# A change to a kernel

A Trainium2 kernel in raw Bass. Each change is traced through the code before it is run; then its result is given, and at the end why.

## The inputs

The reference program's inputs, by name, type and shape:

~~~text
x: float32 [4, 2048, 512]
ctx_2048: float32 [4, 77, 1024]
mask_BxS2_if0: int32 [4, 77]
L0_xattn_W_in: float32 [512, 512]
L0_xattn_b_in: float32 [512]
L0_xattn_g_res: float32 [512]
L0_xattn_g_init: float32 [1024]
L0_ffn_clip_x: float32 [1]
L0_ffn_clip_down: float32 [1]
L0_ffn_w_gate: float32 [1408, 512]
L0_ffn_w_up: float32 [1408, 512]
L0_ffn_w_down: float32 [512, 1408]
~~~

## The kernel

This version passes the check below. Parts that the changes do not touch are left out, as marked.

~~~python
import math
from contextlib import ExitStack
import numpy as np
import concourse.bass as bass
from concourse import mybir
F32 = mybir.dt.float32
F16 = mybir.dt.float16
BF16 = mybir.dt.bfloat16
I32 = mybir.dt.int32
ALU = mybir.AluOpType
ACT = mybir.ActivationFunctionType
AX = mybir.AxisListType
P = 128
BATCH, SEQ, D = 4, 2048, 512
DG = 1024
NP = 77
INNER = 1408
TILES = BATCH * SEQ // P
GT = 4
GROUPS = TILES // GT
GTOK = GT * P
KC = D // P
IC = INNER // P
PAIRS = GROUPS // 2
PT = 2 * GT
PARTS = ((0, 4), (4, 8), (8, IC))
LN_EPS, RMS_EPS, EPSILON = 1e-5, 1e-5, 1e-3
QMAX = 127.0
MAGIC = 1.5 * 2.0 ** 23
# ... lines 30 to 33 left out
def at_least(eng, sem, value):
    if not isinstance(value, int) or value > 0:
        eng.wait_ge(sem, value)
def build(nc, x_in, ctx_in, lens_in, w_in, b_in, g_res, g_init, clip_x, clip_down, w_gate, w_up, w_down, out):
    x_v = x_in.rearrange("b s d -> (b s) d").rearrange("(g p j) d -> g p (j d)", g=GROUPS, p=P)
    out_v = out.rearrange("b s d -> (b s) d").rearrange("(g p j) d -> g p (j d)", g=GROUPS, p=P)
    h_dram = nc.dram_tensor("h_spill", [GROUPS, P, IC * GTOK], F32).ap()
    es = ExitStack()
    with es:
# ... lines 43 to 46 left out
        xs = sb("xs", [P, TILES * D], F32)
        x2 = xs[:, :].rearrange("p (t d) -> p t d", d=D)
        wgu = sb("wgu", [P, 2 * KC * INNER], BF16)
        wguT = wgu[:, :].rearrange("p (w k i) -> p w k i", w=2, k=KC)
        wd = sb("wd", [P, IC * D], BF16)
        wdT = wd[:, :].rearrange("p (c e) -> p c e", c=IC)
        work = sb("work", [P, 44032 // 4], F32)
        id32 = sb("id32", [P, P], F32)
        id16 = sb("id16", [P, P], BF16)
        magic = sb("magic", [P, 1], F32)
        minus_one = sb("minus_one", [P, 1], F32)
        def view(lo, n_bytes, dt):
            return work[:, lo // 4:(lo + n_bytes) // 4].bitcast(dt)
        whi = view(0, 4096, F16).rearrange("p (k e) -> p k e", k=KC)
        wlo = view(4096, 4096, F16).rearrange("p (k e) -> p k e", k=KC)
        hot = view(8192, 16384, F16)[0:NP, :].rearrange("q (g p j) -> q g p j", g=GROUPS, j=GT)
        hot_b = view(8192, 16384, F16)[0:NP, :].rearrange("q (b t) -> q b t", b=BATCH)
        tabhi = view(24576, 4096, F16)[0:NP, :].rearrange("q (b e) -> q b e", b=BATCH)
        tablo = view(28672, 4096, F16)[0:NP, :].rearrange("q (b e) -> q b e", b=BATCH)
        xn = view(32768, 4096, F32).rearrange("p (s d) -> p s d", s=2)
        hiT = view(36864, 2048, F16).rearrange("p (s k n) -> p s k n", s=2, k=KC)
        loT = view(38912, 2048, F16).rearrange("p (s k n) -> p s k n", s=2, k=KC)
        h2 = view(0, 22528, F32).rearrange("p (c n) -> p c n", c=IC)
        xqT = view(22528, 8192, BF16).rearrange("p (s k n) -> p s k n", s=2, k=KC)
        v2 = view(30720, 4096, F32).rearrange("p (j d) -> p j d", j=2)
# ... lines 72 to 77 stand in the diff
        def scratch(lo, n_bytes, dt):
            return xs[:, lo // 4:(lo + n_bytes) // 4].bitcast(dt)
        w_raw = scratch(32768, 8192, F32).rearrange("p (c d) -> p c d", c=KC)
        squares = scratch(32768, 4096, F32)[0:NP, :]
        ctx_s = scratch(40960, 16384, F32)[0:NP, :].rearrange("q (b d) -> q b d", b=BATCH)
        wp = scratch(57344, 8192, F32).rearrange("p (k e) -> p k e", k=KC)
        dep = scratch(65536, 8192, F32)[0:NP, :].rearrange("q (b e) -> q b e", b=BATCH)
        iota_t = scratch(73728, 4096, F16)[0:NP, :]
        ge = scratch(77824, 8192, F16)[0:NP, :].rearrange("q (s t) -> q s t", s=2)
        cnt = scratch(86016, 8192, F16)[0:NP, :].rearrange("q (s t) -> q s t", s=2)
        pos = scratch(94208, 4 * (BATCH + BATCH * NP), F32)[0:NP, :]
        neg = scratch(95744, 4 * (BATCH + BATCH * NP), F32)[0:NP, :]
        b_row = scratch(98304, 2048, F32)[0:NP, :]
        gi_row = scratch(100352, 2048, F32)[0:NP, :]
        lmat = scratch(102400, 512, F32)[0:NP, 0:NP]
        lmat_r = scratch(102912, 4 * BATCH * NP, F32)[0:NP, :].rearrange("q (b p) -> q b p", b=BATCH)
        tri = scratch(104448, 512, F32)[0:NP, 0:NP]
        low = scratch(104960, 512, F32)[0:NP, 0:NP]
        ones16 = scratch(105472, 256, F16)[0:NP, 0:NP]
        raw_dn = scratch(106496, 4 * INNER, F32)
        raw_gu = scratch(114688, 8192, F32).rearrange("p (u d) -> p u d", u=4)
# ... lines 99 to 102 left out
        nm2 = small("nm2", TILES)
        ssq = small("ssq", TILES)
        msq = small("msq", TILES)
        r2 = small("r2", TILES)
        bq = small("bq", TILES)
        EARLY = TILES - PT
# ... lines 109 to 112 left out
        wscale = small("wscale", 2 * IC + KC)
        wsc = wscale[:, 0:2 * IC].rearrange("p (w c) -> p w c", w=2)
        winv = small("winv", 5)
        bound = small("bound", 2)
        sgu = small("sgu", 2 * IC)
        hm = small("hm", 2 * IC)
        hrun = small("hrun", 2 * IC)
# ... lines 120 to 141 left out
        bank = [es.enter_context(nc.psum_tensor(f"bank{i}", [P, 512], F32)) for i in range(8)]
        psT, psO, psSq = bank[0:2], bank[2:4], bank[4:6]
        psG, psU, psX = bank[0:2], bank[2:4], bank[4:6]
# ... lines 145 to 164 left out
        (xvar_ready, xstd_done, first_ready, first_scaled, first_rounded, first_done, xinv_ready, sgu_ready,
         xmax_ready, xroot_done, xscale_ready, v_done, rnd_done, xq_done, xq_turned,
         xqT_done, gate_done, up_done, silu_done, h_done, hmax_done, hrun_done, hscale_ready) = [sem(n) for n in (
            "xvar_ready xstd_done first_ready first_scaled first_rounded first_done xinv_ready sgu_ready "
            "xmax_ready xroot_done xscale_ready v_done rnd_done xq_done xq_turned "
            "xqT_done gate_done up_done silu_done h_done hmax_done hrun_done hscale_ready").split()]
        h_stored = [sem(f"h_stored{p}") for p in range(3)]
        h_loaded = [[sem(f"h_loaded{b}{p}") for p in range(3)] for b in range(2)]
        (hs_first, hr_first, hq_first, hs_done, hr_done, hq_done, part_used, y_summed, y_scaled, y_added,
         y_added_dve) = [sem(n) for n in (
            "hs_first hr_first hq_first hs_done hr_done hq_done part_used y_summed y_scaled y_added "
# ... lines 176 to 178 left out
        class At:
            def __init__(self, i):
                self.i = i
                self.static = isinstance(i, int)
            def tile(self, off):
                return PT * self.i + off
            def group(self, off):
                return 2 * self.i + off
            def chunk(self, off):
                return 2 * IC * self.i + off
            def col(self, off):
                t = self.tile(off)
                return slice(t, t + 1) if self.static else bass.ds(t, 1)
            def batch(self, off):
                return self.tile(off) // (SEQ // P)
            def loads(self, n):
                return self.i + (n + 1) // 2
            def has(self, off, unit, total):
                return not self.static or 0 <= unit * self.i + off < total
        def gu_chunks(at):
            return 2 if not at.static else max(0, min(2, IC - 2 * at.i))
        def gu_before(at):
            return 2 if not at.static else (gu_chunks(At(at.i - 1)) if at.i else 0)
        def gu_count(at):
            return 4 * at.i if not at.static else min(4 * at.i, 2 * IC)
        def has_dn(at):
            return not at.static or at.i < KC
        def dn_before(at):
            return not at.static or 1 <= at.i <= KC
        def weight_pairs(eng, body):
            body(At(0))
            with eng.Fori(1, KC) as i:
                body(At(i))
            for i in range(KC, PAIRS):
                body(At(i))
        CHUNKS = SEQ // 512
        PIECES = [(b, c) for b in range(BATCH) for c in (*range(CHUNKS), "recurrence")]
        for b, place in ((1, 11), (BATCH - 1, 17)):
            PIECES.remove((b, "recurrence"))
            PIECES.insert(place, (b, "recurrence"))
# ... lines 219 to 236 stand in the diff
        def _(sp):
            with nc.allow_non_contiguous_dma(reason="a few hundred numbers"):
                sp.dma_start(lens_i[0:NP, :], lens_in.rearrange("b q -> q b")).then_inc(lens_loaded, 16)
                sp.dma_start(w_raw, w_in.rearrange("(c p) d -> p c d", p=P)).then_inc(win_loaded, 16)
                sp.dma_start(gcol[:, :], g_res.rearrange("(k p) -> p k", p=P)).then_inc(gcol_loaded, 16)
            def load_x(at, h):
                at_least(sp, x_loaded[h], 16 * at.i)
                sp.dma_start(xs[:, bass.ds(at.group(h) * (GT * D), GT * D)],
                             x_v[at.group(h), :, :]).then_inc(x_loaded[h], 16)
            load_x(At(0), 0)
            load_x(At(0), 1)
            w_gu = [w.rearrange("(c p) d -> c p d", p=P) for w in (w_gate, w_up)]
            w_dn = w_down.rearrange("(c p) i -> c p i", p=P)
            def load_pair(at):
                n = gu_chunks(at)
                if n:
                    at_least(sp, gu_nat_ready, gu_count(at))
                    for w in range(2):
                        rows = w_gu[w][bass.ds(2 * at.i, n), :, :].rearrange("c p d -> p c d")
                        sp.dma_start(raw_gu[:, w * n:(w + 1) * n, :], rows).then_inc(gu_loaded, 16)
                if at.static and at.i == 6:
                    sp.wait_ge(gu_nat_ready, 2 * IC)
                load_x(At(at.i + 1), 0)
                if has_dn(at):
                    at_least(sp, dn_nat_ready, at.i)
                    sp.dma_start(raw_dn, w_dn[at.i, :, :]).then_inc(dn_loaded, 16)
                if at.static and at.i == 5:
                    sp.wait_ge(dn_nat_ready, KC)
                if at.static and at.i == 6:
                    sp.wait_ge(gu_turned, IC + 1)
                    sp.wait_ge(dn_turned, 2 * KC)
                load_x(At(at.i + 1), 1)
            load_pair(At(0))
            sp.wait_ge(scratch_free, 1)
            with sp.Fori(1, KC) as i:
                load_pair(At(i))
# ... lines 273 to 302 stand in the diff
                if by_dve(at, off, GT - 1):
                    sp.wait_ge(y_added, 4 * GROUPS - 6)
# ... lines 305 to 315 stand in the diff
                sp.dma_start(out_v[end, :, lo:lo + n], xs[:, end * GT * D + lo:end * GT * D + lo + n]
                             ).then_inc(stored[1], 16)
            sp.wait_ge(stored[0], 16 * PAIRS)
            sp.wait_ge(stored[1], 16 * PAIRS + 16)
        @block.gpsimd
        def _(pool):
            nc.gpsimd.memset(tri, 1.0).then_inc(pool_step, 1)
            nc.gpsimd.memset(id32[:, :], 0.0).then_inc(pool_step, 1)
            pool.wait_ge(pool_step, 2)
            nc.gpsimd.affine_select(out=low, in_=tri, compare_op=ALU.is_gt, fill=0.0, base=0,
                                    pattern=[[-1, NP]], channel_multiplier=1).then_inc(pool_step, 1)
            nc.gpsimd.affine_select(out=id32[:, :], in_=id32[:, :], compare_op=ALU.not_equal, fill=1.0, base=0,
                                    pattern=[[-1, P]], channel_multiplier=1).then_inc(id_made, 1)
            pool.wait_ge(pool_step, 3)
            nc.gpsimd.affine_select(out=tri, in_=tri, compare_op=ALU.is_ge, fill=0.0, base=0,
                                    pattern=[[1, NP]], channel_multiplier=-1).then_inc(tri_made, 1)
            nc.gpsimd.memset(ones16, 1.0).then_inc(pool_step, 1)
            nc.gpsimd.memset(lmat, 0.0).then_inc(pool_step, 1)
            nc.gpsimd.iota(pcol[:, :], [[0, 1]], base=0, channel_multiplier=1,
                           allow_small_or_imprecise_dtypes=True).then_inc(pool_step, 1)
            nc.gpsimd.iota(iota_t, [[1, SEQ]], base=0, channel_multiplier=0,
# ... lines 337 to 349 left out
            nc.gpsimd.memset(hrun[:, :], 0.0).then_inc(lmat_made, 1)
            def reduce(n, one, every):
                pool.wait_ge(to_reduce, n)
                nc.gpsimd.partition_all_reduce(s(every), s(one), P, bass.bass_isa.ReduceOp.max).then_inc(reduced, 1)
            reduce(1, "wtop", "wtop_all")
            def integers(at):
                for u in range(2 * gu_chunks(at)):
                    pool.wait_ge(gu_shifted, gu_count(at) + u + 1)
                    if u == 0:
                        at_least(pool, gu_turned, 2 * at.i)
                    nc.gpsimd.tensor_tensor(nat_gu[:, u, :], raw_gu[:, u, :], magic[:, 0:1].to_broadcast([P, D]),
                                            ALU.subtract).then_inc(gu_nat_ready, 1)
                if has_dn(at):
                    pool.wait_ge(dn_shifted, at.i + 1)
                    at_least(pool, dn_turned, 2 * at.i)
                    nc.gpsimd.tensor_tensor(nat_dn, raw_dn, magic[:, 0:1].to_broadcast([P, INNER]), ALU.subtract
                                            ).then_inc(dn_nat_ready, 1)
            weight_pairs(pool, integers)
            reduce(2, "xsq", "xsq_all")
            reduce(3, "hmax", "hmax_all")
            def add_y(at):
# ... lines 371 to 377 stand in the diff
        @block.tensor
        def _(pe):
            pe.wait_ge(tri_made, 1)
            pe.wait_ge(lens_ready, 1)
            nc.tensor.matmul(bank[4][0:NP, 0:BATCH], tri, lens_f[0:NP, :], start=True, stop=True)
            for b in range(BATCH):
                last = nc.tensor.matmul(bank[4][0:NP, BATCH + b * NP:BATCH + (b + 1) * NP],
                                        lens_f[0:NP, b:b + 1].to_broadcast([NP, NP]), tri, start=True, stop=True)
            last.then_inc(ends_done, 1)
            pe.wait_ge(win_loaded, 16)
            for k in range(KC):
                for c in range(KC):
                    last = nc.tensor.transpose(bank[k][:, c * P:(c + 1) * P], w_raw[:, c, k * P:(k + 1) * P],
                                               id32[:, :])
                last.then_inc(w_turned, 1)
            def piece(b, c):
                n = PIECES.index((b, c))
                ps = bank[6 + n % 2][0:NP, :]
                if n >= 2:
                    b2, c2 = PIECES[n - 2]
                    if c2 == "recurrence":
# ... lines 399 to 411 left out
            def turn(at, off):
                pe.wait_ge(xn_done, at.tile(off + 1))
                at_least(pe, lo_done, at.tile(off - 1))
# ... lines 415 to 418 left out
            def product(at, off):
# ... lines 420 to 422 left out
                at_least(pe, x2_done, at.tile(off - 1))
                for k in range(KC):
                    nc.tensor.matmul(ps, hiT[:, z, k, :], whi[:, k, :], start=(k == 0), stop=False)
                    if at.static and at.i == 0 and off == 0:
                        pe.wait_ge(wlo_done, k + 1)
                    nc.tensor.matmul(ps, hiT[:, z, k, :], wlo[:, k, :], start=False, stop=False)
                if at.static and at.i == 0 and off == 0:
                    pe.wait_ge(tablo_done, 1)
                one_hot = hot[:, at.group(off // GT), :, off % GT]
# ... lines 432 to 449 left out
            def turn_dn(at, z):
# ... lines 451 to 454 left out
                for c in range(8 * z, min(8 * z + 8, IC)):
                    last = nc.tensor.transpose(ps[:, c - 8 * z, :], nat_dn[:, c * P:(c + 1) * P], id16[:, :])
                last.then_inc(dn_turned, 1)
            def phase1(at):
                for m in range(PT):
# ... lines 460 to 464 left out
                    if at.has(m + 1, PT, TILES):
                        turn(at, m + 1)
                    product(at, m)
                    if at.static and at.i == 0:
# ... lines 469 to 472 left out
            turn(At(0), 0)
            weight_pairs(pe, phase1)
            pe.wait_ge(lo_done, TILES)
            for z in range(2):
                pe.wait_ge(weights_taken[z], (IC + 1) // 2 + KC)
            for j in range(GT):
                pe.wait_ge(xn_done, TILES + j + 1)
# ... lines 480 to 482 left out
            def turn_xq(at, goff, jj):
                n = 2 * at.group(goff - 1) + jj
                pe.wait_ge(xq_done, n + 1)
                at_least(pe, xqT_done, n - 1)
# ... lines 487 to 491 left out
            def phase2(at):
                for h in range(2):
                    first = at.static and at.group(h) == 0
                    if not first:
                        pe.wait_ge(xqT_done, 2 * at.group(h - 1) + 2)
                    for c in range(IC):
                        n = h * IC + c
                        at_least(pe, silu_done, at.chunk(n - 1))
# ... lines 500 to 505 left out
                        at_least(pe, h_done, at.chunk(n - 1))
                        for k in range(KC):
                            last = nc.tensor.matmul(psU[n % 2][:, :], wguT[:, 1, k, c * P:(c + 1) * P], xqT[:, h, k, :],
                                                    start=(k == 0), stop=(k == KC - 1))
                        last.then_inc(up_done, 1)
                        if c in (4, 7) and at.has(h + 1, 2, GROUPS):
                            turn_xq(at, h + 1, (4, 7).index(c))
            pairs(pe, phase2)
            for c in range(KC):
                k = 2 * IC + c
# ... lines 516 to 518 left out
            def phase3(at):
                for h in range(2):
                    if at.static and at.i == 0 and h == 1:
                        pe.wait_ge(sdrow_taken, 1)
                    at_least(pe, y_scaled, at.tile(GT * (h - 1)))
                    for p, (c0, c1) in enumerate(PARTS):
                        for lo, hi in pieces_h(at, h, p):
                            if hi < c1:
                                pe.wait_ge(hq_first, hi)
                            else:
                                pe.wait_ge(hq_done, 3 * at.group(h) + p + 1)
                            for j in range(GT):
                                for c in range(lo, hi):
                                    last = nc.tensor.matmul(bank[4 * h + j][:, :], hq[:, c, j * P:(j + 1) * P],
                                                            wdT[:, c, :], start=(c == 0), stop=(c == IC - 1))
                                if hi == IC:
# ... lines 535 to 537 left out
            pairs(pe, phase3)
        @block.scalar
        def _(act):
# ... lines 541 to 569 left out
            def normalise(at, off):
                if off % GT == 0:
                    act.wait_ge(norm_ready, at.group(off // GT) + 1)
                at_least(act, turned, at.tile(off - 1))
# ... lines 574 to 577 left out
            def high(at, off):
                act.wait_ge(turned, at.tile(off + 1))
                at_least(act, mm_done, at.tile(off - 1))
                z = off % 2
                nc.scalar.copy(hiT[:, z].rearrange("p k n -> p (k n)"), psT[z][:, :]).then_inc(hi_done, 1)
            def squares2(at, off):
                act.wait_ge(mean_done, at.tile(off + 1))
                at_least(act, max_done, at.tile(off - 1))
# ... lines 586 to 588 left out
            def root(at, goff):
                z = goff % 2
                act.wait_ge(var_ready, at.group(goff) + 1)
# ... lines 592 to 602 left out
            def take_gu(at, w):
# ... lines 604 to 606 left out
                to = wguT[:, w, :, bass.ds((at.i - 1) * (2 * P), n * P)].rearrange("p k (c i) -> p k c i", c=n)
                nc.scalar.copy(to, ps[:, :, 0:n, :]).then_inc(weights_taken[w], 1)
            def take_dn(at, z):
                act.wait_ge(dn_turned, 2 * at.i - 1 + z)
                ps = bank[6 + z][:, :].bitcast(BF16).rearrange("p (c e) -> p c e", e=P)
                c0, c1 = 8 * z, min(8 * z + 8, IC)
                nc.scalar.copy(wdT[:, c0:c1, bass.ds((at.i - 1) * P, P)], ps[:, 0:c1 - c0, :]).then_inc(weights_taken[z], 1)
            def phase1(at):
                for m in range(PT):
                    if at.has(m + 1, PT, TILES):
                        high(at, m + 1)
                    if m % GT == 1 and at.has(m // GT + 1, 2, GROUPS):
                        root(at, m // GT + 1)
                    if at.has(m + 2, PT, TILES):
# ... lines 621 to 630 left out
                    if at.static and at.i == 0:
                        setup_part(m)
                    if at.static and at.i == PAIRS - 1:
# ... lines 634 to 638 left out
                    if at.has(m - 2, PT, TILES):
                        squares2(at, m - 2)
            def normalise_first(j):
                if j == 0:
                    act.wait_ge(first_ready, 1)
                act.wait_ge(turned, TILES + j - 1)
# ... lines 645 to 666 left out
            root(At(0), 0)
            act.wait_ge(w_scale_ready, 1)
            for k in range(KC):
                nc.scalar.activation(whi[:, k, :], wp[:, k, :], ACT.Copy, scale=s("w_up")).then_inc(whi_done, 1)
                if k == 0:
                    normalise(At(0), 0)
            normalise(At(0), 1)
            high(At(0), 0)
# ... lines 675 to 677 left out
            squares2(At(PAIRS), -2)
            squares2(At(PAIRS), -1)
# ... lines 680 to 685 left out
            act.wait_ge(turned, TILES + GT)
# ... lines 687 to 693 left out
            def scale_x(at, goff, j):
                if at.static and at.group(goff) == 1 and j == 0:
                    act.wait_ge(first_rounded, KC)
                    act.wait_ge(xscale_ready, 1)
                at_least(act, rnd_done, 2 * at.group(goff - 1) + j // 2)
                off = GT * goff + j
                nc.scalar.activation(v2[:, j % 2, :], x2[:, at.tile(off), :], ACT.Identity, scale=r2[:, at.col(off)],
                                     bias=bq[:, at.col(off)]).then_inc(v_done, 1)
            def take_xqT(at, goff, jj):
                act.wait_ge(xq_turned, 2 * at.group(goff - 1) + jj + 1)
                ps = psX[jj][:, :].bitcast(BF16).rearrange("p (j k n) -> p j k n", j=2, k=KC)
                to = xqT[:, goff % 2, :, 2 * jj * P:2 * (jj + 1) * P].rearrange("p k (j n) -> p j k n", j=2)
                nc.scalar.copy(to, ps).then_inc(xqT_done, 1)
            def phase2(at):
                for h in range(2):
                    for c in range(IC):
                        n = h * IC + c
                        act.wait_ge(gate_done, at.chunk(n + 1))
                        at_least(act, h_done, at.chunk(n - 1))
                        nc.scalar.activation(sil[:, n % 2, :], psG[n % 2][:, :], ACT.Silu, scale=sgu[:, c:c + 1]
                                             ).then_inc(silu_done, 1)
                        if at.has(h + 1, 2, GROUPS):
                            if c in (0, 1, 3, 4):
                                scale_x(at, h + 1, (0, 1, 3, 4).index(c))
                            if c in (6, 9):
                                take_xqT(at, h + 1, (6, 9).index(c))
            pairs(act, phase2)
# ... lines 721 to 730 stand in the diff
                for h in range(2):
                    if at.has(h + 1, 2, GROUPS):
                        scale_h(at, h + 1)
            scale_h(At(0), 0)
            pairs(act, phase3)
        @block.vector
        def _(dve):
            steps = [0]
            def link(ins):
                steps[0] += 1
                ins.then_inc(dve_step, 1)
                dve.wait_ge(dve_step, steps[0])
            nc.vector.memset(magic[:, :], MAGIC).then_inc(dve_step, 1)
            nc.vector.memset(minus_one[:, :], -1.0).then_inc(dve_step, 1)
            steps[0] += 2
            dve.wait_ge(lens_loaded, 16)
            nc.vector.tensor_copy(lens_f[0:NP, :], lens_i[0:NP, :]).then_inc(lens_ready, 1)
            dve.wait_ge(ends_done, 1)
            link(nc.vector.tensor_scalar(pos, bank[4][0:NP, 0:BATCH + BATCH * NP], 1.0, None, ALU.subtract))
            link(nc.vector.tensor_scalar(neg, pos, 0.0, float(SEQ), ALU.is_lt, ALU.mult))
            link(nc.vector.tensor_tensor(pos, pos, neg, ALU.add))
            link(nc.vector.tensor_scalar(neg, pos, 0.0, 2.0 ** 20, ALU.is_lt, ALU.mult))
            link(nc.vector.tensor_tensor(pos, pos, neg, ALU.add))
            for b in range(BATCH):
                at_b = BATCH + b * NP
                last = nc.vector.scalar_tensor_tensor(neg[:, at_b:at_b + NP], pos[:, at_b:at_b + NP], pos[:, b:b + 1],
                                                      low, ALU.is_equal, ALU.mult)
            link(last)
            link(nc.vector.tensor_reduce(first[0:NP, :], neg[:, BATCH:].rearrange("q (b r) -> q b r", b=BATCH),
                                         AX.X, ALU.max))
            link(nc.vector.tensor_scalar(first[0:NP, :], first[0:NP, :], 0.0, None, ALU.is_equal))
            def reached(b):
                if b >= 2:
                    dve.wait_ge(counted, CHUNKS * (b - 1))
                nc.vector.tensor_scalar(ge[:, b % 2, :], iota_t, pos[:, b:b + 1], first[0:NP, b:b + 1],
                                        ALU.is_ge, ALU.mult).then_inc(ge_ready, 1)
# ... lines 767 to 769 left out
            for k in range(KC):
                dve.wait_ge(w_turned, k + 1)
                nc.vector.tensor_scalar(wp[:, k, :], bank[k][:, :], gcol[:, k:k + 1], None, ALU.mult).then_inc(w_taken, 1)
            dve.wait_ge(cols_loaded, 32)
            nc.vector.tensor_reduce(bound[:, 0:1], gi_col[:, :], AX.X, ALU.max, apply_absolute_value=True).then_inc(
                dve_step, 1)
            nc.vector.tensor_reduce(bound[:, 1:2], b_col[:, :], AX.X, ALU.max, apply_absolute_value=True).then_inc(
# ... lines 777 to 779 left out
            link(nc.vector.tensor_reduce(s("wtop"), wp, AX.XY, ALU.max, apply_absolute_value=True))
            link(nc.vector.scalar_tensor_tensor(bound[:, 0:1], bound[:, 0:1], 1.01 * math.sqrt(DG), bound[:, 1:2],
                                                ALU.mult, ALU.add))
            link(nc.vector.scalar_tensor_tensor(s("wtop"), bound[:, 0:1], 1.0 / X_UP, s("wtop"), ALU.mult, ALU.max))
            nc.vector.tensor_scalar(s("wtop"), s("wtop"), 1e-30, None, ALU.max).then_inc(to_reduce, 1)
            def var_ctx(b0, b1):
                dve.wait_ge(act_step, b1)
                nc.vector.tensor_scalar(css[0:NP, BATCH + b0:BATCH + b1], css[0:NP, b0:b1], 1.0 / DG, RMS_EPS,
                                        ALU.mult, ALU.add).then_inc(ctx_var, 1)
            def norm_ctx(b0, b1):
# ... lines 790 to 792 left out
                for b in range(b0, b1):
                    k = 2 * BATCH + b
                    last = nc.vector.tensor_scalar(lmat_r[:, b, :], lmat, css[0:NP, k:k + 1], None, ALU.mult)
                last.then_inc(ctx_normed, 1)
            def one_hot(b):
                dve.wait_ge(cnt_taken, CHUNKS * (b + 1))
                nc.vector.tensor_scalar(hot_b[:, b, :], cnt[:, b % 2, :], pcol[0:NP, :], HOT,
                                        ALU.is_equal, ALU.mult).then_inc(hot_done, 1)
            def table(b):
# ... lines 802 to 804 left out
                nc.vector.tensor_tensor(dep[:, b, :], bank[6 + PIECES.index((b, "recurrence")) % 2][0:NP, :], gi_row,
                                        ALU.mult).then_inc(dep_taken, 1)
                dve.wait_ge(dep_taken, b + 1)
                nc.vector.tensor_tensor(dep[:, b, :], dep[:, b, :], b_row, ALU.add).then_inc(dep_ready, 1)
            def low_tab(b):
                dve.wait_ge(tabhi_done, b + 1)
                nc.vector.scalar_tensor_tensor(tablo[:, b, :], dep[:, b, :], s("tab_up")[0:NP, :], tabhi[:, b, :],
                                               ALU.mult, ALU.subtract).then_inc(tablo_done, 1)
            def bn(at, off):
                if off % GT == 0:
                    dve.wait_ge(x_loaded[off // GT % 2], 16 * at.loads(off // GT + 1))
                nc.vector.bn_stats(stv[:, off // GT % 2, off % GT, :], x2[:, at.tile(off), :]).then_inc(stats_done, 1)
            def gather(at, goff):
# ... lines 818 to 821 left out
                nc.vector.tensor_scalar(vv[:, GT * z:GT * z + GT], mvv[:, z, :, 1], (1.0 + RMS_EPS) / X_UP ** 2,
                                        LN_EPS * RMS_EPS / X_UP ** 2, ALU.mult, ALU.add).then_inc(var_ready, 1)
            def inverse(at, goff):
                z = goff % 2
                c = slice(GT * z, GT * z + GT)
                dve.wait_ge(std_ready, at.group(goff) + 1)
                nc.vector.reciprocal(rr[:, c], vv[:, c]).then_inc(rr_done, 1)
                dve.wait_ge(rr_done, at.group(goff) + 1)
                nc.vector.scalar_tensor_tensor(nm[:, c], mvv[:, z, :, 0], -1.0, rr[:, c], ALU.mult, ALU.mult
                                               ).then_inc(norm_ready, 1)
            def low_part(at, off):
                z = off % 2
                dve.wait_ge(hi_done, at.tile(off + 1))
                at_least(dve, mm_done, at.tile(off - 1))
                nc.vector.tensor_tensor(loT[:, z].rearrange("p k n -> p (k n)"), psT[z][:, :],
                                        hiT[:, z].rearrange("p k n -> p (k n)"), ALU.subtract).then_inc(lo_done, 1)
            def residual(at, off):
                dve.wait_ge(mm_done, at.tile(off + 1))
                t = at.tile(off)
                nc.vector.scalar_tensor_tensor(x2[:, t, :], psO[off % 2][:, :], s("down"), x2[:, t, :], ALU.mult,
                                               ALU.add, accum_out=sum2[:, off % PT:off % PT + 1]).then_inc(x2_done, 1)
            def mean(at, off):
                dve.wait_ge(x2_done, at.tile(off + 1))
                nc.vector.tensor_scalar(nm2[:, at.col(off)], sum2[:, off % PT:off % PT + 1], -1.0 / D, None, ALU.mult
                                        ).then_inc(mean_done, 1)
            def largest(at, off):
                dve.wait_ge(sq_done, at.tile(off + 1))
                nc.vector.tensor_reduce(msq[:, at.col(off)], psSq[off % 2][:, :], AX.X, ALU.max).then_inc(max_done, 1)
            def max_dn(at):
                dve.wait_ge(dn_loaded, 16 * at.i + 16)
                nc.vector.tensor_reduce(wmax[:, 4:5], raw_dn, AX.X, ALU.max, apply_absolute_value=True
                                        ).then_inc(dn_max_done, 1)
            def scale_dn(at):
                dve.wait_ge(dn_max_done, at.i + 1)
                k = 2 * IC + at.i
                col = slice(k, k + 1) if at.static else bass.ds(k, 1)
                nc.vector.tensor_scalar(wmax[:, 4:5], wmax[:, 4:5], 1.0 / QMAX, None, ALU.mult).then_inc(dn_scale_done, 1)
                dve.wait_ge(dn_scale_done, at.i + 1)
                at_least(dve, dn_shifted, at.i)
                nc.vector.reciprocal(winv[:, 4:5], wmax[:, 4:5]).then_inc(dn_inv_ready, 1)
                nc.vector.tensor_copy(wscale[:, col], wmax[:, 4:5])
            def max_gu(at, u):
                if u == 0:
                    dve.wait_ge(gu_loaded, 32 * at.i + 32)
                nc.vector.tensor_reduce(wmax[:, u:u + 1], raw_gu[:, u, :], AX.X, ALU.max, apply_absolute_value=True
                                        ).then_inc(gu_max_done, 1)
            def scale_gu(at):
                n = gu_chunks(at)
                dve.wait_ge(gu_max_done, gu_count(at) + 2 * n)
                nc.vector.tensor_scalar(wmax[:, 0:2 * n], wmax[:, 0:2 * n], 1.0 / QMAX, None, ALU.mult
                                        ).then_inc(gu_scale_done, 1)
                dve.wait_ge(gu_scale_done, at.i + 1)
                at_least(dve, gu_shifted, gu_count(at))
# ... lines 875 to 877 left out
            def phase1(at):
                for m in range(PT):
                    if at.has(m + 1, PT, TILES):
                        low_part(at, m + 1)
                    if at.has(m - 1, PT, TILES):
                        residual(at, m - 1)
                    goff, j = (m + 1) // GT + 1, 2 * ((m + 1) % GT)
                    group_next = m % GT in (0, GT - 1) and at.has(goff, 2, GROUPS)
                    if group_next:
                        bn(at, GT * goff + j)
                    if at.has(m - 1, PT, TILES):
# ... lines 889 to 893 left out
                    if m % GT == 1 and at.has(m // GT + 1, 2, GROUPS):
                        inverse(at, m // GT + 1)
                    if at.has(m - 3, PT, TILES):
# ... lines 897 to 908 left out
                    if at.static and at.i == 0:
                        setup_part(m)
                    if at.static and at.i == PAIRS - 1 and m == 2:
                        dve.wait_ge(sq_done, EARLY)
                        nc.vector.tensor_scalar(t64[:, 0:EARLY], ssq[:, 0:EARLY], 1.0 / D, LN_EPS, ALU.mult, ALU.add
                                                ).then_inc(xvar_ready, 1)
                    if at.static and at.i == PAIRS - 1 and m == 4:
                        early_norms()
            def newton(root, square, tmp):
                link(nc.vector.reciprocal(tmp, root))
                link(nc.vector.tensor_tensor(tmp, tmp, square, ALU.mult))
                link(nc.vector.tensor_tensor(tmp, tmp, root, ALU.add))
                link(nc.vector.tensor_scalar(root, tmp, 0.5, None, ALU.mult))
            def early_norms():
# ... lines 923 to 925 left out
                link(nc.vector.tensor_tensor(tmp64[:, e], tmp64[:, e], msq[:, e], ALU.mult))
                link(nc.vector.tensor_reduce(xpart[:, 0:1], tmp64[:, e], AX.X, ALU.max))
# ... lines 928 to 930 left out
                nc.vector.tensor_tensor(bq[:, 0:GT], nm2[:, 0:GT], r2[:, 0:GT], ALU.mult).then_inc(first_ready, 1)
            def setup_part(m):
# ... lines 933 to 950 left out
                if m == 7:
# ... lines 952 to 956 left out
                    nc.vector.tensor_scalar(s("sigx", 2), s("sigx", 2), 1.0 / QMAX, None, ALU.mult).then_inc(
                        scratch_free, 1)
            for j in range(GT):
                bn(At(0), j)
# ... lines 961 to 964 left out
            gather(At(0), 0)
            dve.wait_ge(reduced, 1)
            link(nc.vector.reciprocal(s("inv_m"), s("wtop_all")))
            nc.vector.tensor_scalar(s("w_up"), s("inv_m"), W_TOP, None, ALU.mult).then_inc(w_scale_ready, 1)
            nc.vector.tensor_scalar(s("down"), s("wtop_all"), 1.0 / (X_UP * W_TOP), None, ALU.mult)
            nc.vector.tensor_scalar(s("tab_up"), s("inv_m"), TAB_TOP, None, ALU.mult).then_inc(w_scale_ready, 1)
            inverse(At(0), 0)
# ... lines 972 to 974 left out
            for k in range(KC):
                dve.wait_ge(whi_done, k + 1)
                nc.vector.scalar_tensor_tensor(wlo[:, k, :], wp[:, k, :], s("w_up"), whi[:, k, :], ALU.mult,
                                               ALU.subtract).then_inc(wlo_done, 1)
            low_part(At(0), 0)
            low_tab(0)
            reached(1)
            bn(At(0), GT)
            bn(At(0), GT + 1)
            weight_pairs(dve, phase1)
            end = At(PAIRS)
            residual(end, -1)
            mean(end, -1)
            largest(end, -3)
            largest(end, -2)
            late = slice(EARLY, TILES)
            dve.wait_ge(sq_done, TILES)
            nc.vector.tensor_scalar(t64[:, late], ssq[:, late], 1.0 / D, LN_EPS, ALU.mult, ALU.add).then_inc(xvar_ready, 1)
            dve.wait_ge(xvar_ready, 2)
            link(nc.vector.reciprocal(tmp64[:, late], t64[:, late]))
            largest(end, -1)
            dve.wait_ge(max_done, TILES)
            link(nc.vector.tensor_tensor(xpart[:, 1:], tmp64[:, late], msq[:, late], ALU.mult))
            nc.vector.tensor_reduce(s("xsq"), xpart[:, :], AX.X, ALU.max).then_inc(to_reduce, 1)
# ... lines 999 to 1004 left out
            newton(s("xmax"), s("xsq_all"), s("tmp"))
            link(nc.vector.tensor_tensor(s("xscale"), s("xmax"), s("sigx"), ALU.mult))
            nc.vector.reciprocal(s("xinv"), s("xscale")).then_inc(xinv_ready, 1)
            nc.vector.tensor_scalar(sgu[:, :], wscale[:, 0:2 * IC], s("xscale"), None, ALU.mult).then_inc(sgu_ready, 1)
            dve.wait_ge(xinv_ready, 1)
            link(nc.vector.tensor_scalar(r2[:, :], r2[:, :], s("xinv"), None, ALU.mult))
            nc.vector.tensor_tensor(bq[:, :], nm2[:, :], r2[:, :], ALU.mult).then_inc(xscale_ready, 1)
            for k in range(KC):
                dve.wait_ge(first_scaled, k + 1)
                nc.vector.tensor_scalar(xqT[:, 0, k, :], v2[:, k % 2, :], MAGIC, QMAX, ALU.subtract, ALU.min
                                        ).then_inc(first_rounded, 1)
                dve.wait_ge(first_rounded, k + 1)
                nc.vector.tensor_scalar(xqT[:, 0, k, :], xqT[:, 0, k, :], -QMAX - 1.0, None, ALU.max
                                        ).then_inc(first_done, 1)
            def round_x(at, goff, jj):
                n = 2 * at.group(goff - 1) + jj
                dve.wait_ge(v_done, 2 * n + 2)
                at_least(dve, xq_turned, n - 1)
                part = xq[:, 2 * jj:2 * jj + 2, :]
                nc.vector.tensor_scalar(part, v2, MAGIC, MAGIC, ALU.add, ALU.subtract).then_inc(rnd_done, 1)
                dve.wait_ge(rnd_done, n + 1)
# ... lines 1026 to 1044 stand in the diff
                            largest_h(at, n - 1)
                largest_h(at, 2 * IC - 1)
                dve.wait_ge(hmax_done, at.chunk(2 * IC))
                nc.vector.tensor_tensor(hrun[:, :], hrun[:, :], hm[:, :], ALU.max).then_inc(hrun_done, 1)
            pairs(dve, phase2)
            dve.wait_ge(hrun_done, PAIRS)
            nc.vector.tensor_reduce(s("hmax"), hrun[:, :], AX.X, ALU.max).then_inc(to_reduce, 1)
            dve.wait_ge(reduced, 3)
            link(nc.vector.tensor_tensor(s("hscale"), s("hmax_all"), s("sigd"), ALU.mult))
            nc.vector.reciprocal(s("hinv"), s("hscale")).then_inc(hscale_ready, 1)
            def round_h(at, h):
                for p, (c0, c1) in enumerate(PARTS):
                    n = 3 * at.group(h) + p
                    if p < 2:
                        at_least(dve, part_used, 2 * at.group(h - 1) + p + 1)
                    else:
                        at_least(dve, y_summed, at.tile(GT * h))
                    for lo, hi in pieces_h(at, h, p):
                        if hi < c1:
# ... lines 1064 to 1077 stand in the diff
                for j in range(GT):
                    dve.wait_ge(y_summed, at.tile(GT * off + j + 1))
                    if by_dve(at, off - 1, j):
                        dve.wait_ge(y_added_dve, j - 1)
                    else:
                        at_least(dve, y_added, at.tile(GT * (off - 1) + j + 1))
                    nc.vector.scalar_tensor_tensor(ys[:, j, :], bank[4 * (off % 2) + j][:, :], s("hscale"),
# ... lines 1085 to 1091 stand in the diff
                    if at.has(h - 1, 2, GROUPS):
                        scale_y(at, h - 1)
                    if at.has(h + 1, 2, GROUPS):
                        round_h(at, h + 1)
            round_h(At(0), 0)
            dve.wait_ge(sdrow_done, 1)
            nc.vector.tensor_copy(sdrow, bank[4][:, :]).then_inc(sdrow_taken, 1)
            pairs(dve, phase3)
            scale_y(At(PAIRS), -1)
INPUTS = ("x", "ctx_2048", "mask_BxS2_if0", "L0_xattn_W_in", "L0_xattn_b_in", "L0_xattn_g_res", "L0_xattn_g_init",
          "L0_ffn_clip_x", "L0_ffn_clip_down", "L0_ffn_w_gate", "L0_ffn_w_up", "L0_ffn_w_down")
def kernel(**inputs):
    import numpy as np
    import concourse.bacc as bacc
    from concourse import mybir
    from concourse.bass_utils import run_bass_kernel_spmd
    nc = bacc.Bacc("TRN2", target_bir_lowering=False, num_devices=1)
    arrays, args = {}, []
    for name in INPUTS:
        a = np.ascontiguousarray(inputs[name])
        arrays[name] = a
# ... lines 1113 to 1117 left out
~~~

## The check

Each version is built for the chip and then run in the instruction-level simulator with its race detector on. The run must end, and the outputs must be finite and agree with the reference within bounds. A version can fail by a data race, a semaphore race, a deadlock, NaN or inf, wrong values, a read of memory that it has not written, or a refusal by the build. The simulator fills memory that was never written with NaN and refuses most reads of bytes that still belong to an earlier tile. The race detector takes semaphore waits and drains, with what follows from them, as order. Queue order serves between TensorE's matmuls and transposes, except in the row-tile case below; on another engine it does not order a compute instruction's write after an earlier compute instruction's read, whatever the distance. It also counts as data races, when nothing orders them, two engines on one PSUM bank and 32-partition quadrant, reads included; two matmuls from different row tiles of one tiling mode into one bank and quadrant; and two Pool instructions in which different Q7 cores both read or both write the same 16 partitions, the cores being counted from each operand's start partition. A wait on an engine's compute instruction covers its earlier compute instructions. Most reads of SBUF or PSUM bytes last written under another tensor's name are refused, padding included.

## Change 1, to the kernel above

~~~diff
--- before.py
+++ after.py
@@ -72,6 +72,8 @@
         xq = view(34816, 4096, BF16).rearrange("p (j d) -> p j d", j=GT)
         sil = view(38912, 4096, F32).rearrange("p (s n) -> p s n", s=2)
         hin = [h2, wgu[:, :].bitcast(F32).rearrange("p (c n) -> p c n", c=IC)]
+        KEPT = 2
+        kept = wgu[:, :].bitcast(F32).rearrange("p (a c r) -> p a c r", a=2 * KC, c=IC)
         hq = view(22528, 11264, BF16).rearrange("p (c n) -> p c n", c=IC)
         ys = view(33792, 8192, F32).rearrange("p (j d) -> p j d", j=GT)
         sdrow = view(41984, 2048, F32)
@@ -219,18 +221,26 @@
         FIRST = CHUNKS + 1
         def pieces_of(m):
             return PIECES[FIRST + 2 * m:FIRST + 2 * m + 2]
+        def in_order(at, off):
+            o = at.group(off)
+            return o + GROUPS - KEPT if at.static and o < KEPT else o - KEPT
         def by_dve(at, off, j):
             if not at.static or at.group(off) < GROUPS - 2:
                 return False
             return at.group(off) == GROUPS - 1 or j >= 2
+        def h_of(at, h, lo, hi):
+            if at.static and at.group(h) == 1:
+                return kept[:, :, lo:hi, :].rearrange("p a c r -> p c a r")
+            return hin[h % 2][:, lo:hi, :].rearrange("p c (a r) -> p c a r", a=2 * KC)
         def pieces_h(at, h, p):
             c0, c1 = PARTS[p]
             if at.static and at.group(h) == 0 and p == 0:
                 return (0, 1), (1, 2), (2, c1)
             return ((c0, c1),)
-        def pairs(eng, body):
-            body(At(0))
-            with eng.Fori(1, PAIRS - 1) as i:
+        def pairs(eng, body, peeled=1):
+            for i in range(peeled):
+                body(At(i))
+            with eng.Fori(peeled, PAIRS - 1) as i:
                 body(At(i))
             body(At(PAIRS - 1))
         @block.sync
@@ -273,30 +283,23 @@
             for i in range(KC, PAIRS - 1):
                 load_pair(At(i))
             def store_h(at):
+                if at.static and at.i == PAIRS - 1:
+                    return
                 for h in range(2):
-                    if at.static and at.group(h) == GROUPS - 1:
-                        continue
                     for p, (c0, c1) in enumerate(PARTS):
                         sp.wait_ge(h_done, at.chunk(IC * h + c1))
                         sp.dma_start(h_dram[at.group(h), :, c0 * GTOK:c1 * GTOK],
                                      h2[:, c0:c1, :].rearrange("p c n -> p (c n)")).then_inc(h_stored[p], 16)
             pairs(sp, store_h)
-            def load_h(group, b):
-                for p, (c0, c1) in enumerate(PARTS):
-                    yield lambda p=p, c0=c0, c1=c1: sp.dma_start(
-                        hin[b][:, c0:c1, :].rearrange("p c n -> p (c n)"),
-                        h_dram[group, :, c0 * GTOK:c1 * GTOK]).then_inc(h_loaded[b][p], 16)
             for p in range(3):
-                sp.wait_ge(h_stored[p], 16 * (GROUPS - 1))
-            sp.wait_ge(up_done, GROUPS * IC)
-            for go in load_h(0, 1):
-                go()
+                sp.wait_ge(h_stored[p], 16 * (GROUPS - KEPT))
             def step(at):
                 for h in range(2):
                     if at.has(h + 2, 2, GROUPS):
-                        for p, go in enumerate(load_h(at.group(h + 1), h)):
+                        for p, (c0, c1) in enumerate(PARTS):
                             sp.wait_ge(hr_done, 3 * at.group(h) + p + 1)
-                            go()
+                            sp.dma_start(hin[h][:, c0:c1, :].rearrange("p c n -> p (c n)"),
+                                         h_dram[at.group(h), :, c0 * GTOK:c1 * GTOK]).then_inc(h_loaded[h][p], 16)
                     if at.has(h - 1, 2, GROUPS):
                         store_out(at, h - 1)
             def store_out(at, off):
@@ -305,11 +308,11 @@
                     sp.wait_ge(y_added_dve, 2)
                 else:
                     sp.wait_ge(y_added, 4 * at.group(off) + 4)
-                group = GROUPS - 1 if at.static and at.group(off) == 0 else at.group(off - 1)
+                group = in_order(at, off)
                 sp.dma_start(out_v[group, :, :], xs[:, bass.ds(group * (GT * D), GT * D)]).then_inc(
                     stored[off % 2], 16)
-            pairs(sp, step)
-            end = GROUPS - 2
+            pairs(sp, step, peeled=2)
+            end = in_order(At(PAIRS), -1)
             for j in range(2):
                 sp.wait_ge(y_added_dve, 2 + 2 * (j + 1))
                 lo, n = j * 2 * D, 2 * D
@@ -371,7 +374,7 @@
                 for m in range(PT):
                     if by_dve(at, m // GT, m % GT):
                         continue
-                    t = TILES - GT + m if at.static and at.group(m // GT) == 0 else at.tile(m - GT)
+                    t = in_order(at, m // GT) * GT + m % GT
                     pool.wait_ge(y_scaled, at.tile(m + 1))
                     nc.gpsimd.tensor_tensor(x2[:, t, :], x2[:, t, :], ys[:, m % GT, :], ALU.add).then_inc(y_added, 1)
             pairs(pool, add_y)
@@ -721,10 +724,9 @@
             act.wait_ge(hscale_ready, 1)
             def scale_h(at, h):
                 for p, (c0, c1) in enumerate(PARTS):
-                    if h % 2 or not (at.static and at.group(h) == 0):
-                        act.wait_ge(h_loaded[h % 2][p], 16 * at.loads(h))
+                    at_least(act, h_loaded[h % 2][p], 16 * (at.i + h // 2))
                     for lo, hi in pieces_h(at, h, p):
-                        part = hin[h % 2][:, lo:hi, :].rearrange("p c n -> p (c n)")
+                        part = h_of(at, h, lo, hi)
                         nc.scalar.activation(part, part, ACT.Identity, scale=s("hinv"), bias=magic[:, 0:1]
                                              ).then_inc(hs_first if hi < c1 else hs_done, 1)
             def phase3(at):
@@ -1026,19 +1028,26 @@
                 nc.vector.tensor_scalar(part, part, QMAX, -QMAX - 1.0, ALU.min, ALU.max).then_inc(xq_done, 1)
             def largest_h(at, n):
                 dve.wait_ge(h_done, at.chunk(n + 1))
-                nc.vector.tensor_reduce(hm[:, n:n + 1], h2[:, n % IC, :], AX.X, ALU.max, apply_absolute_value=True
-                                        ).then_inc(hmax_done, 1)
+                h = kept[:, :, n % IC, :] if is_kept(at, n) else h2[:, n % IC, :]
+                nc.vector.tensor_reduce(hm[:, n:n + 1], h, AX.XY if is_kept(at, n) else AX.X, ALU.max,
+                                        apply_absolute_value=True).then_inc(hmax_done, 1)
+            def is_kept(at, n):
+                return at.static and at.i == PAIRS - 1 and n >= IC
             def phase2(at):
                 for h in range(2):
                     for c in range(IC):
                         n = h * IC + c
                         for p, (c0, _) in enumerate(PARTS):
-                            if c == c0:
+                            if c == c0 and not is_kept(at, n):
                                 at_least(dve, h_stored[p], 16 * at.group(h))
                         dve.wait_ge(silu_done, at.chunk(n + 1))
                         dve.wait_ge(up_done, at.chunk(n + 1))
-                        nc.vector.scalar_tensor_tensor(h2[:, c, :], psU[n % 2][:, :], sgu[:, IC + c:IC + c + 1],
-                                                       sil[:, n % 2, :], ALU.mult, ALU.mult).then_inc(h_done, 1)
+                        to, up, gate = h2[:, c, :], psU[n % 2][:, :], sil[:, n % 2, :]
+                        if is_kept(at, n):
+                            to, (up, gate) = kept[:, :, c, :], (v.rearrange("p (a r) -> p a r", a=2 * KC)
+                                                                for v in (up, gate))
+                        nc.vector.scalar_tensor_tensor(to, up, sgu[:, IC + c:IC + c + 1], gate, ALU.mult, ALU.mult
+                                                       ).then_inc(h_done, 1)
                         if c in (2, 5) and at.has(h + 1, 2, GROUPS):
                             round_x(at, h + 1, (2, 5).index(c))
                         if n:
@@ -1064,14 +1073,14 @@
                             dve.wait_ge(hs_first, hi)
                         else:
                             dve.wait_ge(hs_done, n + 1)
-                        part = hq[:, lo:hi, :].rearrange("p c n -> p (c n)")
-                        whole = hin[h % 2][:, lo:hi, :].rearrange("p c n -> p (c n)")
-                        nc.vector.tensor_scalar(part, whole, MAGIC, QMAX, ALU.subtract, ALU.min
+                        part = hq[:, lo:hi, :].rearrange("p c (a r) -> p c a r", a=2 * KC)
+                        nc.vector.tensor_scalar(part, h_of(at, h, lo, hi), MAGIC, QMAX, ALU.subtract, ALU.min
                                                 ).then_inc(hr_first if hi < c1 else hr_done, 1)
                         if hi < c1:
                             dve.wait_ge(hr_first, hi)
                         else:
                             dve.wait_ge(hr_done, n + 1)
+                        part = hq[:, lo:hi, :].rearrange("p c n -> p (c n)")
                         nc.vector.tensor_scalar(part, part, -QMAX - 1.0, None, ALU.max
                                                 ).then_inc(hq_first if hi < c1 else hq_done, 1)
             def scale_y(at, off):
@@ -1085,7 +1094,7 @@
                                                    sdrow, ALU.mult, ALU.mult).then_inc(y_scaled, 1)
                     if by_dve(at, off, j):
                         dve.wait_ge(y_scaled, at.tile(GT * off + j + 1))
-                        t = TILES - 2 * GT + j + (0 if at.group(off) == GROUPS - 1 else -GT)
+                        t = in_order(at, off) * GT + j
                         nc.vector.tensor_tensor(x2[:, t, :], x2[:, t, :], ys[:, j, :], ALU.add).then_inc(y_added_dve, 1)
             def phase3(at):
                 for h in range(2):
~~~

### Trace

1. The hunks.
   - `KEPT = 2` and `kept`: a second f32 view of `wgu`, shaped [P, a=8, c=11, r=64].
   - `in_order` maps a phase-3 position to its group; `h_of` picks the view; `pairs` gains `peeled`.
   - `store_h` skips all of pair 7. The first load into `hin[1]` goes, with its `up_done` wait; the `h_stored` target drops to 16*14. `step` now loads `h_dram[at.group(h)]`.
   - `store_out`, `end`, `add_y` and `scale_y` take group or tile numbers from `in_order`.
   - `scale_h` changes its `h_loaded` count and operand view.
   - `largest_h` and DVE `phase2` put the last group in `kept`.
   - `round_h` uses four-dimensional views.

2. Constants. TILES = 64, GROUPS = 16, PAIRS = 8, IC = 11, KC = 4. `wgu` holds 2*4*1408 bf16 = 22528 bytes = 5632 f32, and 8*11*64 = 5632, so `kept` fits exactly. Element (a, c, r) sits at f32 offset 704a + 64c + r. One (w, k) weight block is 1408 bf16 = 704 f32, and 128 weights are 64 f32. So `kept[:, :, c, :]` covers exactly the bytes of `wguT[:, :, :, c*P:(c+1)*P]`.

3. Does phase 2 overwrite weights that PE still needs? For group 15, chunk c, DVE first runs `dve.wait_ge(up_done, at.chunk(n + 1))`. That increment sits on the last up matmul of this chunk. The Trainium skill's TensorE page says matmuls complete in program order, so gate and up of chunk c, and every earlier group, have finished. Chunks c+1 and later read other columns. Closed by the `up_done` wait; the older ACT writes of the weights come before it through PE's `weights_taken` waits.

4. Operands of the kept write. `to` is [P, 8, 64] in SBUF, `up` is PSUM reshaped to [P, 8, 64], and `gate` is SBUF. One tensor input comes from PSUM, and the output is f32 SBUF. The generator takes the old `up` and `gate` as a tuple before rebinding, so the unpacking is sound. `largest_h` reduces [P, 8, 64] over `AX.XY`; `wp` is already reduced that way. For n = 11 the call `largest_h(at, 10)` takes `h2`, and n = 21 takes `kept`, matching the writers.

5. Stores. `store_h` runs pairs 0 to 6, so groups 0 to 13, giving 16*14 = 224 per semaphore. Group 14's writes into `h2` wait for 16*14 = 224, which is reachable. Group 15 skips that wait and does not touch `h2`. SP waits for 224 before phase 3 loads. No deadlock here.

6. Order mapping. Positions 0 and 1 give groups 14 and 15; position o from 2 gives o-2. SP has At(0) and At(1) static, so `store_out(At(1), -1)` sees o = 1 and gets 15. The first dynamic SP trip is i = 2, o = 3, group 1. In `add_y` the dynamic trips start at o = 2. The DVE additions take positions 14 and 15, groups 12 and 13, and `end` is 13. These agree with one another.

7. Load counts. `16 * (at.i + h // 2)`: At(0) with h = 0 or 1 gives 0, correct for resident groups. At(0) with h = 2 gives 16, the first load of buffer 0; At(1) with h = 1 gives 16, the first of buffer 1. A middle trip, At(4) with h = 2, gives 80, position 10, the fifth load of buffer 0. Closed by the count itself.

8. First load of buffer 0. For h = 0 in At(0), SP waits for `hr_done` 1, 2, 3 and then loads `hin[0][:, c0:c1, :]`. Group 14 lies in `h2` with plain chunk-major layout, so part p of the load covers only the part already rounded. The later in-place max is on `hq`, not `h2`. Good.

9. First load of buffer 1. For h = 1 in At(0), SP runs `sp.wait_ge(hr_done, 3 * at.group(h) + p + 1)` with values 4, 5, 6, and then writes `hin[h][:, c0:c1, :]`. Question: does part p of `hin[1]` cover the same bytes as part p of `kept`? `hin[1]` is "p (c n)" with 512 f32 per chunk. Part 0, chunks 0 to 3, is f32 offsets 0 to 2047.

10. What DVE reads from `kept`. For part 1, `h_of` gives chunks 4 to 7, at 704a + 256 to 704a + 511. For a = 0 that is 256 to 511, for a = 1 it is 960 to 1215, for a = 2 it is 1664 to 1919. All three lie inside 0 to 2047. Part 2, chunks 8 to 10, takes 704a + 512 to 704a + 703, with a = 0 and 1 inside as well. So the load of part 0 overwrites values of parts 1 and 2.

11. Is there a line that orders those reads before the load? Each position adds three to `hr_done`: position 0's two small pieces use `hr_first`, its remaining piece and parts 1 and 2 use `hr_done`. Value 4 is therefore position 1's part 0. On DVE, the part 1 read of `kept` comes after that increment: in the part loop it follows the max on `hq` and the wait `at_least(dve, part_used, 2 * at.group(h - 1) + p + 1)`, value 2. SP waits for nothing beyond 4 before its DMA; `store_out` stands after the loads in that trip. The earlier waits, `h_stored` and `hr_done` 1 to 3, concern earlier events.

12. The ACT side. `scale_h(At(0), 1)` runs with no load wait and rewrites `kept` parts 1 and 2 in place, then increments `hs_done`. SP never waits on `hs_done`. Value 4 follows only from `hs_done` 4, so ACT's part 1 write (count 5) is also unordered with the DMA, unless ACT happens to be ahead. DVE's read is unordered in any case.

13. Correction of scope to step 9: parts 1 and 2 repeat the fault. After value 5, the load writes f32 2048 to 4095, which holds chunks 8 to 10 for a = 3 and 4, not yet rounded. After value 6 all three are rounded, so only the last load is safe.

14. Remaining places. `scale_h` and `round_h` views are partition plus three free dimensions with the unit step last; the largest step of 704 is small, and the same element order (c, a, r) on both sides matches `hq`'s chunk layout. Later buffer 1 groups use `hin[1]` on both sides. No refusal is visible.

15. Weighing. The layout overlap is fixed by arithmetic, and the missing order holds on every schedule: the DMA into `wgu` at `hr_done` 4 and DVE's part 1 read of `kept` have no semaphore between them. Wrong values could follow if the DMA lands early, but the race is what the detector meets first. Forecast: a data race on `wgu` early in phase 3.

Verdict before the run: it fails with a data race (chance of passing: 4 in 100).

### Result

The version failed with a data race.

~~~text
RaceCondition: Single-core race (core 0)
WRITE(wgu) without proper synchronization with prior op WRITE(wgu) which is Activation instruction #576, but this WRITE is only synchronized with Activation instructions through #575. The current op is SDMA packets on HWDGE queue of SP (qSPDynamicHW) engines 0,1,2,3,4,5,6,7,8,9,10,11,12,13,14,15 (#80 on engine 0).
Prior Instruction I-4493 : ACT Activation out=[dt.float32@wgu_set+256:[[5632, 128], [64, 4], [704, 8], [1, 64]]] in=[dt.float32@wgu_set+256:[[5632, 128], [64, 4], [704, 8], [1, 64]], dt.float32@magic_set:[[1, 128], [1, 1]], dt.float32@sc_set+18:[[24, 128], [1, 1]], 0] func=ActivationFunctionType.Identity  update:S[hs_done]++1
Current Instruction I-226 :  SP DMACopy wait:S[hr_done]>=4 out=[dt.float32@wgu_set:[[5632, 128], [1, 2048]]] in=[dt.float32@h_spill_set+720896:[[5632, 128], [1, 2048]]] queue=qSPDynamicHW mode=Copy oob_is_err=True cce_op=AluOpType.bypass single_packet=False ant_dge_precooked=True  update:S[h_loaded10]+=16
~~~

## Trying a fix

Step 12 found it. I-4493, at offset 256 of wgu with four chunks of 64 in eight strides of 704, is ACT's part 1 scaling of `kept`. I-226 writes 0 to 2047 after `hr_done` 4 only. The first `hin[1]` load needs 6 before every part.

~~~diff
--- before.py
+++ after.py
@@ -298,5 +298,6 @@
                     if at.has(h + 2, 2, GROUPS):
                         for p, (c0, c1) in enumerate(PARTS):
-                            sp.wait_ge(hr_done, 3 * at.group(h) + p + 1)
+                            whole = at.static and at.group(h) == 1
+                            sp.wait_ge(hr_done, 6 if whole else 3 * at.group(h) + p + 1)
                             sp.dma_start(hin[h][:, c0:c1, :].rearrange("p c n -> p (c n)"),
                                          h_dram[at.group(h), :, c0 * GTOK:c1 * GTOK]).then_inc(h_loaded[h][p], 16)
~~~

Value 6 follows DVE's last read of `kept`, which itself follows `hs_done` 6, so all ACT writes and DVE reads precede all three loads. Reaching 6 needs no load: position 1 is resident, and its `part_used` and `y_summed` waits rest on position 0. Later positions use the plain layout on both sides and keep their part waits. The remaining risk is a later fault in left-out lines or in the reordered outputs, which the early race may have hidden. Chance of passing: 89 in 100.

The patched version passed the check.

The passing run confirms that the refills of `hin[1]` in `step(At(0))` are now ordered after ACT's and DVE's use of `kept`; it was made in the simulator, not on a chip. The patch cures the fault. Value 6 is no excess for any part, since the parts of the two layouts interleave. It gives up the overlap of the first two refills with position 1's later rounding. The printed code shows no other place to mend.

## Why change 1 failed

A refill may start only when each earlier write and read of the bytes it covers is ordered before it, whichever part of the old view those bytes belonged to. The rule comes from the bytes of `kept` and `hin[1]` and from the `hr_done` wait. Before the change `hin[1]` was loaded and read in one chunk-major layout, so `p + 1` sufficed. The Trainium skill's architecture page says engines run in parallel and synchronise only through semaphores, so a chip could lose group 15's unread values (not run).

The trace in hindsight. Step 13 opens by saying that parts 1 and 2 repeat the fault, but the refill of part 2 waits for value 6 and is safe, as the end of that step says. Steps 9 to 12 decided the case. Step 12 names the pair reported; step 15 puts DVE's part 1 read forward instead, which is equally unordered but not the pair in the message. Step 12's reservation, "unless ACT happens to be ahead", does not hold: being ahead gives no order.

To carry over. When a buffer is given a second view with another axis order, recompute which bytes each part covers in both views. A per-part wait that freed a part in the old layout need not free the same bytes in the new one.
